# A change to a kernel

A Trainium2 kernel in raw Bass. Each change is traced through the code before it is run; then its result is given, and at the end why.

## The inputs

From the reference program:

~~~python
kernel_name = 'mk_hybrid_d1_jaxref_r8_fd46b3'
~~~

The reference program's inputs, by name, type and shape:

~~~text
L0_attn_a_X: float32 [1, 2048, 128]
L0_attn_a_Wq: float32 [4, 128, 128]
L0_attn_a_Wk: float32 [4, 128, 128]
L0_attn_a_Wv: float32 [4, 128, 128]
L0_attn_a_Wg: float32 [4, 128, 128]
L0_attn_a_Wo: float32 [4, 128, 128]
L0_attn_a_W1: float32 [4, 128, 256]
L0_attn_a_W2: float32 [4, 256, 128]
L0_attn_a_ln_scale: float32 [128]
L0_attn_a_ln_bias: float32 [128]
L0_attn_a_gn_scale: float32 [4, 128]
L0_attn_a_gn_bias: float32 [4, 128]
L0_attn_b_conv_w: float32 [128, 1, 4]
L0_attn_b_conv_b: float32 [128]
L0_attn_b_qk_w: float32 [256, 128]
L0_attn_b_v_w: float32 [256, 128]
L0_attn_b_g_w: float32 [256, 128]
L0_attn_b_g_b: float32 [256]
L0_attn_b_o_w: float32 [128, 256]
L0_attn_b_ln_g: float32 [128]
L0_attn_b_ln_b: float32 [128]
L0_attn_b_freqs: float32 [16, 16]
L0_attn_b_gamma: float32 [16, 1, 1]
L0_ffn_gate_w: float32 [8, 128]
L0_ffn_shared_gate: float32 [256, 128]
L0_ffn_shared_up: float32 [256, 128]
L0_ffn_shared_down: float32 [128, 256]
L0_ffn_r_gate: float32 [8, 256, 128]
L0_ffn_r_up: float32 [8, 256, 128]
L0_ffn_r_down: float32 [8, 128, 256]
~~~

## The kernel

This version passes the check below. Parts that the changes do not touch are left out, as marked.

~~~python
from contextlib import ExitStack
import numpy as np
import concourse.bass as bass
from concourse import mybir
ALU = mybir.AluOpType
ACT = mybir.ActivationFunctionType
AX = mybir.AxisListType
F32 = mybir.dt.float32
I32 = mybir.dt.int32
P = 128
T = 2048
NCH = T // P
D = 128
LAYERS, HEADS, DH, FA = 4, 8, 16, 256
# ... lines 15 to 23 left out
EXPERTS, FE = 8, 256
TILES = NCH + EXPERTS
# ... lines 26 to 29 left out
def routing_tables():
    earlier = (np.arange(P)[:, None] < np.arange(P)[None, :]).astype(np.float32)
    ones = np.ones((P, P), np.float32)
    rows = [EXPERTS - np.arange(EXPERTS), np.arange(TILES),
            (np.arange(EXPERTS * NCH) % NCH != 0)]
    return np.concatenate([earlier, ones] + [np.tile(r.astype(np.float32)[None], (P, 1)) for r in rows], 1)
def retention_tables():
# ... lines 37 to 41 left out
    cos, sin = np.cos(ang), np.sin(ang)
# ... lines 43 to 46 left out
    st = np.zeros((T, 2, HEADS, DH // 2, 2))
    for a, (dec, sg) in enumerate(((up, 1.0), (down, -1.0))):
# ... lines 49 to 57 left out
    dec = np.repeat((gam[head] ** P)[:, None], NCH, 1)
    dec[:, NCH - 1] = 0.0
    eye = np.eye(P, dtype=np.float32)
    small = np.concatenate([eye, causal, block, hm, dec, routing_tables()], 1).astype(np.float32)
    return rot, np.ascontiguousarray(small)
def wait(eng, sem, value):
    if isinstance(value, int) and value <= 0:
        return
    eng.wait_ge(sem, value)
def spread(ap, axis, n):
    shape = list(ap.shape)
    shape[axis] = n
    return ap.broadcast_to(shape)
def build(nc, a, outs):
    ctx = ExitStack()
    with ctx:
        def sb(name, shape, dt=F32):
            return ctx.enter_context(nc.sbuf_tensor(name, shape, dt))
        def sem(name):
            return ctx.enter_context(nc.semaphore(name))
        xin = sb("xin", [P, NCH, D])
# ... lines 79 to 81 left out
        eye, causal, block = small[:, 0:P], small[:, P:2 * P], small[:, 2 * P:3 * P]
        headmask = small[:, 3 * P:3 * P + PER_TILE]
        decay = small[:, 3 * P + PER_TILE:3 * P + PER_TILE + NCH]
        banks = ctx.enter_context(nc.psum_tensor("banks", [P, 8, 512], F32))
# ... lines 86 to 99 left out
        rows_back = nc.dram_tensor("rows_back", (T + TILES * P, D), F32).ap()
        ffn_sems = ffn_semaphores(nc, ctx)
        loaded_x = sem("loaded_x")
        loaded_small = sem("loaded_small")
        loaded_ffn = sem("loaded_ffn")
# ... lines 105 to 117 stand in the diff
        ffn(nc, 1, xin, stats, ffn_w, rows_in, rows_back, token_ids, eye, route, banks, loaded_ffn,
            ffn_sems, None, outs)
def rsqrt_steps(eng, v, y, tmp, chain, count, done, out):
    n = count + 1
    eng.tensor_scalar(y.bitcast(I32), v.bitcast(I32), -0.5, SEED, ALU.mult, ALU.add).then_inc(chain, 1)
    yield
    eng.wait_ge(chain, n)
    eng.tensor_tensor(tmp, y, y, ALU.mult).then_inc(chain, 1)
    yield
    eng.wait_ge(chain, n + 1)
    eng.tensor_tensor(tmp, tmp, v, ALU.mult).then_inc(chain, 1)
    yield
    eng.wait_ge(chain, n + 2)
    eng.scalar_tensor_tensor(out=y, in0=tmp, scalar=3 * SEED_SCALE ** 2, in1=y, op0=ALU.subtract,
                             op1=ALU.mult).then_inc(chain, 1)
    yield
    eng.wait_ge(chain, n + 3)
    eng.tensor_tensor(tmp, y, y, ALU.mult).then_inc(chain, 1)
    yield
    eng.wait_ge(chain, n + 4)
    eng.tensor_tensor(tmp, tmp, v, ALU.mult).then_inc(chain, 1)
    yield
    eng.wait_ge(chain, n + 5)
    eng.scalar_tensor_tensor(out=tmp, in0=tmp, scalar=STEP_SCALE ** 2 * 10 / 3, in1=tmp, op0=ALU.subtract,
                             op1=ALU.mult).then_inc(chain, 1)
    yield
    eng.wait_ge(chain, n + 6)
    eng.scalar_tensor_tensor(out=out, in0=tmp, scalar=5 * STEP_SCALE ** 4, in1=y, op0=ALU.add,
                             op1=ALU.mult).then_inc(done, 1)
# ... lines 147 to 150 left out
def retention(nc, a, xin, resid, out_stats, consts, small, banks, loaded_x, loaded_small, ffn_w, rows_in,
              token_ids, loaded_ffn):
    eye, causal, block, headmask, decay = consts
    ctx = ExitStack()
    with ctx:
        def sb(name, shape, dt=F32):
            return ctx.enter_context(nc.sbuf_tensor(name, shape, dt))
        def sem(name):
            return ctx.enter_context(nc.semaphore(name))
# ... lines 160 to 202 left out
        s = {n: sem(n) for n in (
# ... lines 204 to 216 left out
        HALF = HEADS // 2
# ... lines 218 to 228 left out
        with nc.Block() as blk:
# ... lines 230 to 254 left out
            def _(act):
# ... lines 256 to 265 left out
                def raw_scores(g, c):
                    wait(act, s["y_ready"], 2 * g + c - 1)
                    wait(act, s["att_ready"], 2 * g + c + 1)
                    act.activation(att[:, c, HALF:HEADS].rearrange("p (r e) n -> p r e n", e=PER_TILE),
                                   b_att[:, 2:4, c], ACT.Copy).then_inc(s["att_raw"], 1)
                def normalised(t, n0, g, last):
                    wait(act, s["nmr_ready"], t + 1)
                    wait(act, s["xzt_ready"], t)
                    for n in range(n0, n0 + 2):
                        ins = act.activation(xz[:, n], resid[:, (g % GROUPS) * 2 + n % 2], ACT.Identity,
                                             scale=rs[:, n:n + 1], bias=nmr[:, n:n + 1])
                    if last:
                        ins.then_inc(s["xz_ready"], 1)
                def step(t, u, on):
# ... lines 280 to 300 left out
                    if on(4):
# ... lines 302 to 305 left out
                        act.activation(ynT[:], b_og[:, 0:256], ACT.Identity,
                                       scale=gn[:, 0, layer(g):layer(g) + 1],
# ... lines 308 to 315 left out
                    if hi > lo:
                        wait(act, s["xzt_ready"], t + 1)
                        act.activation(xzT[:, lo:hi].rearrange("p a b -> p (a b)"),
                                       b_xv[:, lo * P:hi * P], ACT.Identity,
                                       scale=lnsb[:, 0:1], bias=lnsb[:, 1:2]).then_inc(s["xzT_sb"], 1)
                    if on(1):
# ... lines 322 to 324 left out
                        for e in range(PER_TILE):
                            ins = act.activation(qexp[:, v % 2, :, e, :], qkT[:, v, 0], ACT.Copy,
                                                 scale=headmask[:, e:e + 1])
# ... lines 328 to 384 left out
            def _(pe):
# ... lines 386 to 388 left out
                def scores(g, v, c):
# ... lines 390 to 392 left out
                    for r in range(4):
                        rows = slice(32 * r, 32 * r + 32)
# ... lines 395 to 397 left out
                def outputs(g, v, c):
# ... lines 399 to 404 left out
                    pe.matmul(out, state[:, c], qkT[:, v, 0, c], start=True, stop=False,
                              skip_group_check=True)
                    for e in range(2):
                        for q in range(4):
                            ins = pe.matmul(out[32 * q:32 * q + 32, :],
                                            ve[:, v, c, q, e].rearrange("p j d -> p (j d)"),
                                            att[:, c, 2 * q + e, :], start=False, stop=(e == 1),
                                            skip_group_check=True)
# ... lines 413 to 519 left out
            def _(dve):
# ... lines 521 to 584 left out
                def gates(g, v):
                    wait(dve, s["v_sb"], g + 1)
                    dve.scalar_tensor_tensor(
                        out=gate[:, g % GROUPS], in0=th[:, v], scalar=1.0, in1=b_xv[:, 256:512],
                        op0=ALU.add, op1=ALU.mult).then_inc(s["gate_ready"], 1)
# ... lines 590 to 607 left out
                def step(t, u, on):
# ... lines 609 to 623 left out
                    if on(4):
                        wait(dve, s["sq_ready"], t - 3)
                        dve.tensor_reduce(mv[:, 4:20, 1], sq[:].rearrange("p c (a d) -> p (c a) d", d=DH),
                                          AX.X, ALU.add).then_inc(s["var_ready"], 1)
# ... lines 628 to 637 left out
                    dve.tensor_scalar(vv[:], mv[:, :, 1], EPS, None, ALU.add).then_inc(s["rs_chain"], 1)
# ... lines 639 to 678 left out
                    if on(5):
# ... lines 680 to 682 left out
                        dve.tensor_tensor(x2, b_og[:, 0:256].rearrange("p (c d) -> p c d", c=2), x2,
                                          ALU.add).then_inc(s["yr_ready"], 1)
# ... lines 685 to 724 left out
def ffn(nc, call, x, stats, w, rows_in, rows_back, token_ids, eye, route, banks, loaded_ffn, sems, tables,
        outs):
    BLK = 4
    ctx = ExitStack()
    with ctx:
        def sb(name, shape, dt=F32):
            return ctx.enter_context(nc.sbuf_tensor(f"ffn{call}_{name}", shape, dt))
# ... lines 732 to 762 left out
        LOADS = 6
# ... lines 764 to 769 left out
        with nc.Block() as blk:
            @blk.sync
            def _(sp):
# ... lines 773 to 775 left out
                def step(t, u, k, on):
                    if on(0):
                        v = t % XT_RING
                        if t >= XT_RING:
# ... lines 780 to 787 stand in the diff
                for b in range(NCH // BLK):
                    part = slice(BLK * b, BLK * b + BLK)
                    sp.dma_start(yg[:, part], by_chunk[:, part]).then_inc(gathered[b], 16)
                if outs is not None:
                    rows = outs.rearrange("b (c p) d -> p (b c) d", p=P)
                    for b in range(NCH // BLK):
                        sp.wait_ge(s["added"], b + 1)
                        part = slice(BLK * b, BLK * b + BLK)
                        sp.dma_start(rows[:, part], x[:, part]).then_inc(s["out_stored"], 16)
                    sp.wait_ge(s["out_stored"], 16 * NCH // BLK)
            @blk.gpsimd
            def _(pool):
# ... lines 800 to 803 left out
                pool.wait_ge(loaded_ffn, 16 * LOADS)
# ... lines 805 to 816 left out
            def _(act):
                for b in range(NCH // 4):
                    act.wait_ge(s["xnT_psum"], b + 1)
                    act.activation(xnT[:, 4 * b:4 * b + 4].rearrange("p a b -> p (a b)"), banks[:, b, :],
                                   ACT.Copy).then_inc(s["xnT_ready"], 1)
                act.wait_ge(s["top_ready"], 1)
                act.activation(score[:], top_logit[:], ACT.Tanh, scale=0.5).then_inc(s["score_tanh"], 1)
# ... lines 824 to 830 left out
                def weights(t):
                    e = act.value_load(expert_of[0:1, t:t + 1], min_val=0, max_val=EXPERTS - 1)
                    wait(act, s["y_psum"], t - WT_RING + 1)
                    act.activation(wt[:, t % WT_RING, 0:ACT_COLS], w["routed"][:, bass.ds(e, 1), 0:ACT_COLS],
                                   ACT.Copy).then_inc(s["wt_ready"], 1)
                for t in range(AHEAD):
                    weights(t)
                def step(t, u, k, on):
                    if on(0):
# ... lines 840 to 842 left out
                        act.activation(xtT[:, v], banks[:, v, 0:P], ACT.Copy).then_inc(s["xtT_ready"], 1)
# ... lines 844 to 855 left out
            def _(pe):
                pe.wait_ge(loaded_ffn, 16 * LOADS)
                def transposes(b):
                    for c in range(4 * b, 4 * b + 4):
                        pe.wait_ge(s["xn_ready"], c + 1)
# ... lines 861 to 907 left out
                def step(t, u, k, on):
                    if on(0):
# ... lines 910 to 912 left out
                        pe.transpose(banks[:, v, 0:P], xt[:, t % XT_RING, 0:D], eye).then_inc(s["xt_psum"], 1)
# ... lines 914 to 924 left out
                    if on(3):
# ... lines 926 to 928 left out
                        for f in range(2):
                            ins = pe.matmul(banks[:, 4 + v, 0:P], hr[:, j % RING, f * P:f * P + P],
                                            wt[:, j % WT_RING, 2 * FE + f * D:2 * FE + f * D + D],
# ... lines 932 to 937 stand in the diff
                    ins = dve.bn_aggr(mv[:, c], stats[:, c])
                ins.then_inc(s["aggr_done"], 1)
                dve.wait_ge(s["aggr_done"], 1)
                dve.tensor_scalar(var[:], mv[:, :, 1], EPS, None, ALU.add).then_inc(s["rs_chain"], 1)
# ... lines 942 to 944 left out
                for c in range(NCH):
                    dve.tensor_scalar(xn[:, c], x[:, c], mv[:, c, 0:1], rs[:, c:c + 1],
                                      ALU.subtract, ALU.mult).then_inc(s["xn_ready"], 1)
                n = [0]
                def link(ins):
                    n[0] += 1
                    ins.then_inc(s["route_chain"], 1)
# ... lines 952 to 957 stand in the diff
                dve.tensor_reduce(top_logit[:], logits, AX.X, ALU.max).then_inc(s["top_ready"], 1)
                dve.wait_ge(s["top_ready"], 1)
                link(dve.tensor_tensor(tied[:], logits, spread(top_logit[:].unsqueeze(2), 2, EXPERTS),
                                       ALU.is_equal))
                link(dve.tensor_tensor(tied[:], tied[:], spread(rev.unsqueeze(1), 1, NCH), ALU.mult))
                link(dve.tensor_reduce(first[:], tied[:], AX.X, ALU.max))
                dve.tensor_tensor(hot[:], spread(first[:].unsqueeze(1), 1, EXPERTS),
                                  spread(rev.unsqueeze(2), 2, NCH), ALU.is_equal).then_inc(s["hot_ready"], 1)
# ... lines 966 to 971 left out
                def shared_add(b):
                    dve.wait_ge(s["shared_ready"], b + 1)
                    part = x[:, BLK * b:BLK * b + BLK]
                    dve.tensor_tensor(part, part, banks[:, 6, :].rearrange("p (c d) -> p c d", c=BLK),
                                      ALU.add).then_inc(s["shared_added"], 1)
                def scaled(b):
                    part = slice(BLK * b, BLK * b + BLK)
# ... lines 979 to 1020 left out
                def weights(t):
# ... lines 1022 to 1027 left out
                def step(t, u, k, on):
# ... lines 1029 to 1037 left out
                        wait(dve, stored[r], stored_before + j // RING * 16)
                        dve.tensor_copy(yt[:, r], banks[:, 4 + v, 0:P]).then_inc(s["yt_ready"], 1)
                    if t + AHEAD < TILES:
# ... lines 1041 to 1048 stand in the diff
                    dve.tensor_tensor(x[:, part], x[:, part], yg[:, part], ALU.add).then_inc(s["added"], 1)
                    if call == 0:
                        dve.wait_ge(s["added"], b + 1)
                        for c in range(BLK * b, BLK * b + BLK):
                            dve.bn_stats(stats[:, c], x[:, c])
# ... lines 1054 to 1066 stand in the diff
        xT = sb("xT", [P, 3 + T])
# ... lines 1068 to 1079 stand in the diff
        one = sb("one", [P, W])
# ... lines 1081 to 1133 stand in the diff
                    act.activation(xT[:, 3 + W * b:3 + W * b + W], banks[:, XT_BANKS[b], :], ACT.Copy) \
                       .then_inc(s["xT_ready"], 1)
                def convolved(b):
                    act.wait_ge(s["conv_ready"], b + 1)
                    act.activation(xc[:, W * b:W * b + W], banks[:, 0, :], ACT.Identity,
                                   bias=w["conv_b"][:, 0:1]).then_inc(s["xc_ready"], 1)
                def squares(b):
                    raw = banks[:, 2:4, :].rearrange("p a b -> p (a b)")
                    act.wait_ge(s["qk_ready"], b + 1)
                    wait(act, s["ss_ready"], b)
                    act.activation(sq[:].rearrange("p a b -> p (a b)"), raw, ACT.Square) \
                       .then_inc(s["sq_ready"], 1)
                    wait(act, s["qt_psum"], b - 1)
                    act.activation(qn[:, b % 2].rearrange("p a b -> p (a b)"), raw, ACT.Copy) \
                       .then_inc(s["raw_ready"], 1)
                def gate(b):
                    act.wait_ge(s["g_ready"], b + 1)
                    wait(act, s["m_ready"], b)
                    for f in range(HALF):
                        ins = act.activation(th[:, f], banks[:, 6 + f, :], ACT.Tanh, scale=0.5,
                                             bias=w["g_b"][:, f:f + 1])
# ... lines 1155 to 1162 stand in the diff
                transposed(2)
                transposed(3)
                squares(0)
# ... lines 1166 to 1168 left out
                for b in range(NB):
                    by_channel(b)
                    if b + 2 < NB:
                        convolved(b + 2)
                        squares(b + 2)
                    if b + 1 < NB:
                        gate(b + 1)
# ... lines 1176 to 1182 stand in the diff
                    for k in range(4):
                        at = k + W * b
                        ins = pe.matmul(banks[:, 0, :], taps[:, k], xT[:, at:at + W],
                                        start=(k == 0), stop=(k == 3))
                    ins.then_inc(s["conv_ready"], 1)
                def transposes(b):
                    pe.wait_ge(s["xn_ready"], 4 * b + 4)
                    for c in range(4):
                        ins = pe.transpose(banks[:, XT_BANKS[b], c * P:c * P + P], xn[:, 4 * b + c], eye)
                    ins.then_inc(s["xt_psum"], 1)
                def queries_keys(b):
                    pe.wait_ge(s["xc_ready"], b + 1)
                    if b == 1:
# ... lines 1196 to 1209 stand in the diff
                        ins = pe.matmul(banks[:, 6 + f, :], w["g"][:, f], xc[:, W * b:W * b + W],
                                        start=True, stop=True)
                    ins.then_inc(s["g_ready"], 1)
                def values(b):
                    wait(pe, s["m_ready"], b)
                    for f in range(HALF):
# ... lines 1216 to 1227 stand in the diff
                                               qn[:, b % 2, c, f * P:f * P + P], eye)
# ... lines 1229 to 1243 stand in the diff
                transposes(2)
                transposes(3)
                queries_keys(0)
                convolution(1)
                gates(0)
# ... lines 1249 to 1264 stand in the diff
            def _(dve):
                for c in range(NCH):
# ... lines 1267 to 1269 left out
                dve.tensor_scalar(var[:], mv[:, :, 1], EPS, None, ALU.add).then_inc(s["rs_chain"], 1)
                dve.wait_ge(s["rs_chain"], 1)
                rsqrt(dve, var[:], vy[:], vt[:], s["rs_chain"], 1, s["rs_ready"], rs[:])
                dve.wait_ge(s["rs_ready"], 1)
# ... lines 1274 to 1280 stand in the diff
                    wait(dve, s["mem_chain"], 2 * b)
                    dve.scalar_tensor_tensor(out=m[:], in0=th[:], scalar=1.0, in1=banks[:, 4:6, :],
# ... lines 1283 to 1292 stand in the diff
                                           ALU.add).then_inc(s["mem_chain"], 1)
# ... lines 1294 to 1300 stand in the diff
                    dve.wait_ge(s["sq_ready"], b + 1)
                    dve.tensor_reduce(ss[:], sq[:].rearrange("p c (a d) -> p (c a) d", d=DH), AX.X,
                                      ALU.add).then_inc(s["ss_ready"], 1)
                    dve.wait_ge(s["ss_ready"], b + 1)
                    at = (RL + 1) * b
                    dve.tensor_scalar(ss[:], ss[:], 1e-24, None, ALU.max).then_inc(s["q_chain"], 1)
                    dve.wait_ge(s["q_chain"], at + 1)
                    newton = rsqrt_steps(dve, ss[:], sy[:], st[:], s["q_chain"], at + 1, s["q_rs"], srs[:])
                    if b >= 1:
                        next(newton)
                        gated(b - 1)
# ... lines 1312 to 1320 stand in the diff
                    yield
                    for f in range(HALF):
                        summed(b, f)
                        yield
# ... lines 1325 to 1334 stand in the diff
                        ins = dve.bn_aggr(omv[:, c], ostats[:, c])
                    ins.then_inc(s["o_chain"], 1)
                    dve.wait_ge(s["o_chain"], n + 2)
                    dve.tensor_scalar(ov[:], omv[:, :, 1], EPS, None, ALU.add).then_inc(s["o_chain"], 1)
                    dve.wait_ge(s["o_chain"], n + 3)
                    for _ in rsqrt_steps(dve, ov[:], oy[:], ot[:], s["o_chain"], n + 3, s["o_rs"], ors[:]):
                        next(between, None)
# ... lines 1342 to 1356 stand in the diff
                for b in range(NB + 2):
                    if b < NB:
                        normalise(b)
                    elif b == NB:
                        gated(b - 1)
                    between = memory(b - 1) if 1 <= b <= NB else iter(())
                    if b >= 2:
# ... lines 1364 to 1385 stand in the diff
            sem("tab_" + n) for n in ("loaded", "chain", "powers", "squares", "angles", "done"))
        self.quarter = sb("quarter", [P, 1])
        self.quarter_set = sem("tab_quarter_set")
        self.links = 0
    def load(self, sp):
        a, w = self.a, self.weights
# ... lines 1392 to 1419 stand in the diff
        pool.memset(self.quarter[:], float(np.pi / 2)).then_inc(self.quarter_set, 1)
        pool.memset(self.dec[:, :, 0:1], 0.5).then_inc(self.powers, 2)
        pool.wait_ge(self.loaded, 16 * self.LOADS)
# ... lines 1423 to 1433 left out
    def double(self, eng, k):
        dec, n = self.dec, 1 << k
        eng.wait_ge(self.powers, 2 * k + 2)
        for f in range(2):
            eng.tensor_scalar(dec[:, f, n:2 * n], dec[:, f, 0:n], self.gam[:, k, f:f + 1], None,
                              ALU.mult).then_inc(self.powers, 1)
    def link(self, dve, ins):
        self.links += 1
        ins.then_inc(self.chain, 1)
        dve.wait_ge(self.chain, self.links)
    def angle(self, dve):
        cos = self.cos
        dve.wait_ge(self.loaded, 16 * self.LOADS)
        for f in range(2):
            self.link(dve, dve.tensor_scalar(cos[:, f], self.times[:], self.freqs[:, f:f + 1], None, ALU.mult))
    def whole_turns(self, dve, part):
        cos, turns = self.cos, self.turns
# ... lines 1451 to 1457 left out
    def finish(self, dve):
        cos = self.cos
        two_pi, c1 = 2 * np.pi, 6.28125
        c2 = float(np.float32(np.floor((two_pi - c1) * 2.0 ** 16) / 2.0 ** 16))
        for c in (c1, c2, float(np.float32(two_pi - c1 - c2))):
# ... lines 1463 to 1475 stand in the diff
        act.activation(self.cos[:], self.cos[:], ACT.Sin, bias=self.quarter[:, 0:1]).then_inc(self.done, 1)
NAMES = ("X", "Wq", "Wk", "Wv", "Wg", "Wo", "W1", "W2", "ln_scale", "ln_bias", "gn_scale", "gn_bias")
def kernel(**inputs):
# ... lines 1479 to 1482 left out
    arrays = {n: np.ascontiguousarray(inputs["L0_attn_a_" + n]) for n in NAMES}
    for n in ("gn_scale", "gn_bias"):
        arrays[n] = np.ascontiguousarray(arrays[n].T)
# ... lines 1486 to 1499 left out
    arrays["o_o"] = np.ascontiguousarray(b["o_w"].T.reshape(2, P, D).transpose(1, 0, 2))
    arrays["o_conv_w"] = np.ascontiguousarray(b["conv_w"].reshape(D, 4))
    arrays["o_g_b"] = np.ascontiguousarray(b["g_b"].reshape(2, P).T)
    for n in ("conv_b", "ln_g", "ln_b"):
# ... lines 1504 to 1509 stand in the diff
           for n, v in arrays.items()}
    out = nc.dram_tensor("out", (1, T, D), F32, kind="ExternalOutput").ap()
    build(nc, aps, out)
    r = run_bass_kernel_spmd(nc, [{"in_" + n: v for n, v in arrays.items()}], core_ids=[0])
    return r.results[0]["out"]
~~~

## The check

Each version is built for the chip and then run in the instruction-level simulator with its race detector on. The run must end, and the outputs must be finite and agree with the reference within bounds. A version can fail by a data race, a semaphore race, a deadlock, NaN or inf, wrong values, a read of memory that it has not written, or a refusal by the build. The simulator fills memory that was never written with NaN and refuses most reads of bytes that still belong to an earlier tile.

## Change 1, to the kernel above

~~~diff
--- before.py
+++ after.py
@@ -105,13 +105,13 @@
         retention(nc, a, xin, resid, stats, (eye, causal, block, headmask, decay), small, banks,
                   loaded_x, loaded_small, ffn_w, rows_in, token_ids, loaded_ffn)
         tabs = {"cos": sb("cos_tab", [P, 2, T]), "dec": sb("dec_tab", [P, 2, T]),
-                "rdec": sb("rdec_tab", [P, 2, T])}
+                "key_dec": sb("key_dec", [P, NCH, 2 * HEADS]), "out_dec": sb("out_dec", [P, NCH, 2 * HEADS])}
         ow = {"qk": sb("qk_sb", [P, 256]), "v": sb("v_sb", [P, 2, P]), "g": sb("g_sb", [P, 2, P]),
-              "o": sb("o_sb", [P, 2, D]), "g_b": sb("g_b_sb", [P, 2]), "conv_w": sb("conv_w_sb", [P, 4]),
+              "o": sb("o_sb", [P, 2, D]), "o_g": sb("o_g_sb", [P, 2, D]), "g_b": sb("g_b_sb", [P, 2]), "conv_w": sb("conv_w_sb", [P, 4]),
               "conv_b": sb("conv_b_sb", [P, 1]), "ln_g": sb("ln_g_sb", [P, D]),
               "ln_b": sb("ln_b_sb", [P, D])}
         with ExitStack() as scratch:
-            tables = OscillatorTables(nc, a, tabs, ow, sem, scratch)
+            tables = OscillatorTables(nc, a, tabs, ow, eye, banks, sem, scratch)
             ffn(nc, 0, xin, stats, ffn_w, rows_in, rows_back, token_ids, eye, route, banks, loaded_ffn,
                 ffn_sems, tables, None)
         oscillator(nc, a, xin, stats, eye, banks, ow, tabs, ffn_sems)
@@ -780,8 +780,6 @@
                             sp.wait_ge(stored[u], stored_before + (t - XT_RING) // RING * 16 + 16)
                         sp.dma_start(xt[:, v], rows_in[call][t * P:t * P + P, :]).then_inc(x_loaded[v], 16)
                 run(step)(sp)
-                if tables:
-                    tables.load_inverse(sp)
                 for r in range(RING):
                     sp.wait_ge(stored[r], stored_before + 16 * TILES // RING)
                 by_chunk = rows_back[0:T].rearrange("(c p) d -> p c d", p=P)
@@ -932,6 +930,8 @@
                                             start=(f == 0), stop=(f == 1))
                         ins.then_inc(s["y_psum"], 1)
                 run(step)(pe)
+                if tables:
+                    tables.by_token(pe)
             @blk.vector
             def _(dve):
                 for c in range(NCH):
@@ -952,6 +952,7 @@
                     dve.wait_ge(s["route_chain"], n[0])
                 if tables:
                     tables.angle(dve)
+                    tables.out_weights(dve)
                 rev = route["rev"]
                 logits = banks[:, 4, 0:NCH * EXPERTS].rearrange("p (c e) -> p c e", e=EXPERTS)
                 dve.wait_ge(s["logits_ready"], NCH // 4)
@@ -1041,8 +1042,8 @@
                         weights(t + AHEAD)
                 run(step)(dve)
                 if tables:
-                    tables.inverse(dve)
                     tables.finish(dve)
+                    tables.token_decays(dve)
                 for b in range(NCH // BLK):
                     part = slice(BLK * b, BLK * b + BLK)
                     dve.wait_ge(gathered[b], 16)
@@ -1054,13 +1055,13 @@
 def oscillator(nc, a, x, stats, eye, banks, w, tabs, ffn_sems):
     NB, W = 4, T // 4
     HALF = 2
-    OUT_BANKS = (1, 1, 1, 0)
+    CENTRED, SCALED = 1, 0
     XT_BANKS = (1, 4, 5, 6)
     ctx = ExitStack()
     with ctx:
         def sb(name, shape, dt=F32):
             return ctx.enter_context(nc.sbuf_tensor("osc_" + name, shape, dt))
-        cos, dec, rdec = tabs["cos"], tabs["dec"], tabs["rdec"]
+        cos, dec, key_dec, out_dec = (tabs[n] for n in ("cos", "dec", "key_dec", "out_dec"))
         mv = sb("mv", [P, NCH, 2])
         var, vy, vt, rs = (sb(n, [P, NCH]) for n in ("var", "vy", "vt", "rs"))
         xn = sb("xn", [P, NCH, D])
@@ -1068,12 +1069,11 @@
         xc = sb("xc", [P, T])
         taps = sb("taps", [P, 4, P])
         sq = sb("sq", [P, 4, 256])
-        ss, sy, st, srs = (sb(n, [P, 64]) for n in ("ss", "sy", "st", "srs"))
+        ss, sy, st, srs, ks, qs = (sb(n, [P, 64]) for n in ("ss", "sy", "st", "srs", "ks", "qs"))
         qn = sb("qn", [P, 2, 4, 256])
-        qT = sb("qT", [P, HALF, 1 + T])
+        kn = sb("kn", [P, 2, 4, 256])
         th = sb("th", [P, HALF, W])
         m = sb("m", [P, HALF, W])
-        ak = sb("ak", [P, 2, HALF, W])
         mem = sb("mem", [P, 2, HALF, W])
         qr = sb("qr", [P, 2, HALF, W])
         read = sb("read", [P, 2, HALF, W])
@@ -1081,53 +1081,27 @@
         ostats = sb("ostats", [P, 4, 6])
         omv = sb("omv", [P, 4, 2])
         ov, oy, ot, ors = (sb(n, [P, 4]) for n in ("ov", "oy", "ot", "ors"))
-        on = sb("on", [P, 2, 4, D])
         s = {n: ctx.enter_context(nc.semaphore(f"osc_{n}")) for n in (
             "edges", "aggr_done", "rs_chain", "rs_ready", "xn_ready", "xt_psum", "xT_ready",
             "taps_ready", "conv_ready", "qr_ready", "xc_ready", "qk_ready", "sq_ready", "raw_ready",
-            "ss_ready", "q_chain", "q_rs", "qn_ready",
-            "qt_psum", "qT_ready", "v_ready", "g_ready", "th_ready", "m_ready", "ak_ready", "kchain",
-            "sum_chain", "mem_chain", "read_ready", "o_ready", "o_chain", "o_rs", "on_ready", "affine", "out_ready",
+            "ss_ready", "q_chain", "q_rs", "scales_ready", "kn_ready", "qn_ready", "cos_ready", "bias_added",
+            "keys_psum", "qt_psum", "v_ready", "g_ready", "th_ready", "m_ready",
+            "keyed", "mem_chain", "read_ready", "o_ready", "o_chain", "o_rs", "out_ready",
             "halved")}
         RL = RS_LINKS
-        def affine(eng, b):
-            eng.wait_ge(s["on_ready"], b + 1)
-            row = lambda n: spread(w[n][:].unsqueeze(1), 1, 4)
-            eng.tensor_tensor(on[:, b % 2], on[:, b % 2], row("ln_g"), ALU.mult).then_inc(s["affine"], 1)
-            eng.wait_ge(s["affine"], 2 * b + 1)
-            eng.tensor_tensor(on[:, b % 2], on[:, b % 2], row("ln_b"), ALU.add).then_inc(s["affine"], 1)
         with nc.Block() as blk:
             @blk.gpsimd
             def _(pool):
                 pool.memset(xT[:, 0:3], 0.0).then_inc(s["edges"], 1)
-                pool.memset(qT[:, :, 0:1], 0.0).then_inc(s["edges"], 1)
                 pool.memset(one[:], 1.0).then_inc(s["edges"], 1)
                 pool.tensor_scalar(w["g_b"][:], w["g_b"][:], 0.5, None, ALU.mult).then_inc(s["halved"], 1)
                 for k in range(4):
                     pool.tensor_scalar(taps[:, k], eye, w["conv_w"][:, k:k + 1], None, ALU.mult) \
                         .then_inc(s["taps_ready"], 1)
-                def keys(b):
-                    pool.wait_ge(s["qT_ready"], b + 1)
-                    wait(pool, s["sum_chain"], b - 1)
-                    blk_t = slice(W * b, W * b + W)
-                    pool.tensor_tensor(ak[:, b % 2], cos[:, :, blk_t], qT[:, :, blk_t], ALU.add) \
-                        .then_inc(s["kchain"], 1)
-                    pool.wait_ge(s["kchain"], b + 1)
-                    pool.tensor_tensor(ak[:, b % 2], ak[:, b % 2], dec[:, :, blk_t], ALU.mult) \
-                        .then_inc(s["ak_ready"], 1)
-                    wait(pool, s["read_ready"], b - 1)
-                    pool.tensor_tensor(qr[:, b % 2], rdec[:, :, blk_t],
-                                       qT[:, :, 1 + W * b:1 + W * b + W], ALU.mult) \
-                        .then_inc(s["qr_ready"], 1)
-                for b in range(NB + 2):
-                    if b < NB:
-                        keys(b)
-                    if 2 <= b <= NB:
-                        affine(pool, b - 2)
                 clear_ffn_semaphores(pool, ffn_sems)
             @blk.scalar
             def _(act):
-                act.wait_ge(s["edges"], 3)
+                act.wait_ge(s["edges"], 2)
                 act.wait_ge(s["halved"], 1)
                 def transposed(b):
                     act.wait_ge(s["xt_psum"], b + 1)
@@ -1155,8 +1129,8 @@
                     ins.then_inc(s["th_ready"], 1)
                 def by_channel(b):
                     act.wait_ge(s["qt_psum"], b + 1)
-                    act.activation(qT[:, :, 1 + W * b:1 + W * b + W], banks[:, 2:4, :], ACT.Copy) \
-                       .then_inc(s["qT_ready"], 1)
+                    wait(act, s["read_ready"], b - 1)
+                    act.activation(qr[:, b % 2], banks[:, 2:4, :], ACT.Copy).then_inc(s["qr_ready"], 1)
                 transposed(0)
                 transposed(1)
                 convolved(0)
@@ -1176,7 +1150,7 @@
             @blk.tensor
             def _(pe):
                 pe.wait_ge(s["taps_ready"], 4)
-                pe.wait_ge(s["edges"], 3)
+                pe.wait_ge(s["edges"], 2)
                 def convolution(b):
                     pe.wait_ge(s["xT_ready"], b + 1)
                     wait(pe, s["xc_ready"], b)
@@ -1196,14 +1170,14 @@
                         pe.wait_ge(s["sq_ready"], 1)
                         pe.wait_ge(s["raw_ready"], 1)
                     elif b > 1:
-                        pe.wait_ge(s["qT_ready"], b - 1)
+                        pe.wait_ge(s["qr_ready"], b - 1)
                     for c in range(4):
                         at = W * b + c * P
                         ins = pe.matmul(banks[:, 2 + c // 2, (c % 2) * 256:(c % 2) * 256 + 256],
                                         xc[:, at:at + P], w["qk"][:], start=True, stop=True)
                     ins.then_inc(s["qk_ready"], 1)
                 def gates(b):
-                    wait(pe, s["th_ready"], b)
+                    wait(pe, s["keyed"], b)
                     if b == 0:
                         pe.wait_ge(s["xT_ready"], NB)
                     for f in range(HALF):
@@ -1216,12 +1190,29 @@
                         ins = pe.matmul(banks[:, 4 + f, :], w["v"][:, f], xc[:, W * b:W * b + W],
                                         start=True, stop=True)
                     ins.then_inc(s["v_ready"], 1)
+                def keys_by_channel(b):
+                    pe.wait_ge(s["th_ready"], b + 1)
+                    pe.wait_ge(s["cos_ready"], b + 1)
+                    for f in range(HALF):
+                        pe.matmul(banks[:, 6 + f, :], eye, cos[:, f, W * b:W * b + W], start=True, stop=False,
+                                  skip_group_check=True)
+                    pe.wait_ge(s["kn_ready"], b + 1)
+                    for f in range(HALF):
+                        out, chs = banks[:, 6 + f, :], slice(f * P, f * P + P)
+                        if b >= 1:
+                            pe.matmul(out[:, 0:1], kn[:, (b - 1) % 2, 3, chs], eye[:, P - 1:P], start=False,
+                                      stop=False, skip_group_check=True)
+                        for c in range(4):
+                            n = P if c < 3 else P - 1
+                            ins = pe.matmul(out[:, 1 + c * P:1 + c * P + n], kn[:, b % 2, c, chs], eye[:, 0:n],
+                                            start=False, stop=(c == 3), skip_group_check=True)
+                    ins.then_inc(s["keys_psum"], 1)
                 def by_channel(b):
                     pe.wait_ge(s["qn_ready"], b + 1)
                     pe.wait_ge(s["sq_ready"], min(b + 2, NB))
                     pe.wait_ge(s["raw_ready"], min(b + 2, NB))
                     if b == NB - 1:
-                        pe.wait_ge(s["qT_ready"], b)
+                        pe.wait_ge(s["qr_ready"], b)
                     for f in range(HALF):
                         for c in range(4):
                             ins = pe.transpose(banks[:, 2 + f, c * P:c * P + P],
@@ -1229,15 +1220,15 @@
                     ins.then_inc(s["qt_psum"], 1)
                 def out(b):
                     pe.wait_ge(s["read_ready"], b + 1)
-                    if b < NB - 1:
-                        wait(pe, s["on_ready"], b)
-                    else:
+                    wait(pe, s["out_ready"], b)
+                    if b == 0:
                         pe.wait_ge(s["xc_ready"], NB)
-                    for c in range(4):
-                        for f in range(HALF):
-                            ins = pe.matmul(banks[:, OUT_BANKS[b], c * P:c * P + P], read[:, b % 2, f, c * P:c * P + P],
-                                            w["o"][:, f], start=(f == 0), stop=(f == 1))
-                    ins.then_inc(s["o_ready"], 1)
+                    for bank, weights in ((CENTRED, w["o"]), (SCALED, w["o_g"])):
+                        for c in range(4):
+                            for f in range(HALF):
+                                ins = pe.matmul(banks[:, bank, c * P:c * P + P], read[:, b % 2, f, c * P:c * P + P],
+                                                weights[:, f], start=(f == 0), stop=(f == 1))
+                        ins.then_inc(s["o_ready"], 1)
                 transposes(0)
                 transposes(1)
                 convolution(0)
@@ -1249,16 +1240,15 @@
                 queries_keys(1)
                 values(0)
                 for b in range(NB):
+                    keys_by_channel(b)
                     by_channel(b)
                     if b + 2 < NB:
                         convolution(b + 2)
-                    if b + 1 < NB:
-                        gates(b + 1)
-                    if b + 2 < NB:
                         queries_keys(b + 2)
                     if b >= 1:
                         out(b - 1)
                     if b + 1 < NB:
+                        gates(b + 1)
                         values(b + 1)
                 out(NB - 1)
             @blk.vector
@@ -1274,7 +1264,16 @@
                 for c in range(NCH):
                     dve.tensor_scalar(xn[:, c], x[:, c], mv[:, c, 0:1], rs[:, c:c + 1],
                                       ALU.subtract, ALU.mult).then_inc(s["xn_ready"], 1)
-                dve.wait_ge(s["edges"], 3)
+                dve.wait_ge(s["edges"], 2)
+                for b in range(NB):
+                    part = x[:, 4 * b:4 * b + 4]
+                    dve.wait_ge(s["xn_ready"], 4 * b + 4)
+                    dve.tensor_tensor(part, part, spread(w["ln_b"][:].unsqueeze(1), 1, 4), ALU.add) \
+                       .then_inc(s["bias_added"], 1)
+                for b in range(NB):
+                    blk_t = slice(W * b, W * b + W)
+                    dve.tensor_tensor(cos[:, :, blk_t], cos[:, :, blk_t], dec[:, :, blk_t], ALU.mult) \
+                       .then_inc(s["cos_ready"], 1)
                 def gated(b):
                     dve.wait_ge(s["th_ready"], b + 1)
                     dve.wait_ge(s["v_ready"], b + 1)
@@ -1283,10 +1282,10 @@
                                              op0=ALU.add, op1=ALU.mult).then_inc(s["m_ready"], 1)
                 def keyed(b):
                     dve.wait_ge(s["m_ready"], b + 1)
-                    dve.wait_ge(s["ak_ready"], b + 1)
-                    dve.tensor_tensor(m[:], m[:], ak[:, b % 2], ALU.mult).then_inc(s["sum_chain"], 1)
+                    dve.wait_ge(s["keys_psum"], b + 1)
+                    dve.tensor_tensor(m[:], m[:], banks[:, 6:8, :], ALU.mult).then_inc(s["keyed"], 1)
                 def summed(b, f):
-                    dve.wait_ge(s["sum_chain"], b + 1)
+                    dve.wait_ge(s["keyed"], b + 1)
                     wait(dve, s["mem_chain"], 2 * b)
                     first = 0.0 if b == 0 else mem[:, (b - 1) % 2, f, W - 1:W]
                     dve.tensor_tensor_scan(mem[:, b % 2, f], one[:], m[:, f], first, ALU.mult,
@@ -1294,7 +1293,7 @@
                 def read_out(b):
                     dve.wait_ge(s["mem_chain"], 2 * b + 2)
                     dve.wait_ge(s["qr_ready"], b + 1)
-                    wait(dve, s["o_ready"], b - 1)
+                    wait(dve, s["o_ready"], 2 * (b - 1))
                     dve.tensor_tensor(read[:, b % 2], mem[:, b % 2], qr[:, b % 2], ALU.mult) \
                        .then_inc(s["read_ready"], 1)
                 def normalise(b):
@@ -1312,9 +1311,19 @@
                     for _ in newton:
                         pass
                     dve.wait_ge(s["q_rs"], b + 1)
+                    chunks = slice(4 * b, 4 * b + 4)
+                    for scale, table in ((ks, key_dec), (qs, out_dec)):
+                        dve.tensor_tensor(scale[:], srs[:], table[:, chunks].rearrange("p c h -> p (c h)"),
+                                          ALU.mult).then_inc(s["scales_ready"], 1)
                     dve.wait_ge(s["raw_ready"], b + 1)
+                    wait(dve, s["keys_psum"], b)
                     heads = qn[:, b % 2].rearrange("p c (a d) -> p (c a) d", d=DH)
-                    dve.tensor_tensor(heads, heads, spread(srs[:].unsqueeze(2), 2, DH), ALU.mult) \
+                    dve.wait_ge(s["scales_ready"], 2 * b + 1)
+                    dve.tensor_tensor(kn[:, b % 2].rearrange("p c (a d) -> p (c a) d", d=DH), heads,
+                                      spread(ks[:].unsqueeze(2), 2, DH), ALU.mult).then_inc(s["kn_ready"], 1)
+                    dve.wait_ge(s["scales_ready"], 2 * b + 2)
+                    dve.wait_ge(s["kn_ready"], b + 1)
+                    dve.tensor_tensor(heads, heads, spread(qs[:].unsqueeze(2), 2, DH), ALU.mult) \
                        .then_inc(s["qn_ready"], 1)
                 def memory(b):
                     keyed(b)
@@ -1325,10 +1334,10 @@
                     read_out(b)
                     yield
                 def norm_out(b, between):
-                    dve.wait_ge(s["o_ready"], b + 1)
+                    dve.wait_ge(s["o_ready"], 2 * b + 1)
                     n = (RL + 3) * b
                     for c in range(4):
-                        ins = dve.bn_stats(ostats[:, c], banks[:, OUT_BANKS[b], c * P:c * P + P])
+                        ins = dve.bn_stats(ostats[:, c], banks[:, CENTRED, c * P:c * P + P])
                     ins.then_inc(s["o_chain"], 1)
                     dve.wait_ge(s["o_chain"], n + 1)
                     for c in range(4):
@@ -1342,15 +1351,13 @@
                     for _ in between:
                         pass
                     dve.wait_ge(s["o_rs"], b + 1)
-                    wait(dve, s["out_ready"], b - 1)
+                    dve.wait_ge(s["o_ready"], 2 * b + 2)
+                    dve.wait_ge(s["bias_added"], b + 1)
                     for c in range(4):
-                        ins = dve.tensor_scalar(on[:, b % 2, c], banks[:, OUT_BANKS[b], c * P:c * P + P],
-                                                omv[:, c, 0:1], ors[:, c:c + 1], ALU.subtract, ALU.mult)
-                    ins.then_inc(s["on_ready"], 1)
-                def add_out(b):
-                    dve.wait_ge(s["affine"], 2 * b + 2)
-                    part = x[:, 4 * b:4 * b + 4]
-                    dve.tensor_tensor(part, part, on[:, b % 2], ALU.add).then_inc(s["out_ready"], 1)
+                        ins = dve.scalar_tensor_tensor(out=x[:, 4 * b + c], in0=banks[:, SCALED, c * P:c * P + P],
+                                                       scalar=ors[:, c:c + 1], in1=x[:, 4 * b + c],
+                                                       op0=ALU.mult, op1=ALU.add)
+                    ins.then_inc(s["out_ready"], 1)
                     dve.wait_ge(s["out_ready"], b + 1)
                     for c in range(4 * b, 4 * b + 4):
                         dve.bn_stats(stats[:, c], x[:, c])
@@ -1364,22 +1371,17 @@
                         norm_out(b - 2, between)
                     for _ in between:
                         pass
-                    if 3 <= b <= NB:
-                        add_out(b - 3)
-                add_out(NB - 2)
-                affine(dve, NB - 1)
-                add_out(NB - 1)
 class OscillatorTables:
-    def __init__(self, nc, a, tabs, weights, sem, scratch):
-        self.nc, self.a, self.weights = nc, a, weights
-        self.cos, self.dec, self.rdec = tabs["cos"], tabs["dec"], tabs["rdec"]
+    def __init__(self, nc, a, tabs, weights, eye, banks, sem, scratch):
+        self.nc, self.a, self.weights, self.eye = nc, a, weights, eye
+        self.cos, self.dec, self.key_dec, self.out_dec = (tabs[n] for n in ("cos", "dec", "key_dec", "out_dec"))
+        self.bank = banks[:, 7, 0:NCH * 2 * HEADS].rearrange("p (c h) -> p c h", h=2 * HEADS)
         def sb(name, shape):
             return scratch.enter_context(nc.sbuf_tensor(name, shape, F32))
         self.times, self.turns = sb("times", [P, T]), sb("turns", [P, 2, T])
-        self.flat = sb("flat", [P, 256])
-        self.rows = [nc.dram_tensor(f"power_rows{n}", (16, T), F32).ap() for n in range(2)]
-        self.rows_out, self.flat_in, self.inverted, self.inverse_out, self.spread_in = (
-            sem("tab_" + n) for n in ("rows_out", "flat_in", "inverted", "inverse_out", "spread_in"))
+        self.out_mean = sb("out_mean", [P, 2])
+        self.gam_row = sb("gam_row", [P, 2 * HEADS])
+        self.token_psum = sem("tab_token_psum")
         self.freqs = sb("freqs_sb", [P, 2])
         self.gam = sb("gam_sb", [P, 12, 2])
         self.loaded, self.chain, self.powers, self.squares, self.angles, self.done = (
@@ -1392,28 +1394,14 @@
         sp.dma_start(self.times[:], a["times"].partition_broadcast(P)).then_inc(self.loaded, 16)
         sp.dma_start(self.freqs[:], a["freqs"]).then_inc(self.loaded, 16)
         sp.dma_start(self.gam[:, 0], a["gamma"]).then_inc(self.loaded, 16)
+        sp.dma_start(self.gam_row[:], a["gamma_row"].partition_broadcast(P)).then_inc(self.loaded, 16)
         for n in ("qk", "v", "g", "o", "conv_w", "g_b"):
             sp.dma_start(w[n][:], a["o_" + n]).then_inc(self.loaded, 16)
         sp.dma_start(w["conv_b"][:], a["o_conv_b"].rearrange("(p o) -> p o", o=1)) \
           .then_inc(self.loaded, 16)
         for n in ("ln_g", "ln_b"):
             sp.dma_start(w[n][:], a["o_" + n].partition_broadcast(P)).then_inc(self.loaded, 16)
-        sp.wait_ge(self.powers, 24)
-        for f in range(2):
-            sp.dma_start(self.rows[0][8 * f:8 * f + 8, :], self.dec[0:P:DH, f, :]).then_inc(self.rows_out, 16)
-        sp.wait_ge(self.rows_out, 32)
-        sp.dma_start(self.flat[:], self.rows[0].rearrange("h (b t) -> (h b) t", t=256)) \
-          .then_inc(self.flat_in, 16)
-    def load_inverse(self, sp):
-        sp.wait_ge(self.inverted, 2)
-        sp.dma_start(self.rows[1].rearrange("h (b t) -> (h b) t", t=256), self.flat[:]) \
-          .then_inc(self.inverse_out, 16)
-        sp.wait_ge(self.inverse_out, 16)
-        for f in range(2):
-            for h in range(8):
-                sp.dma_start(self.rdec[DH * h:DH * h + DH, f, :],
-                             self.rows[1][8 * f + h, :].partition_broadcast(DH)).then_inc(self.spread_in, 16)
-    LOADS = 12
+    LOADS = 13
     DOUBLINGS, BY_POOL = 11, 9
     def decays(self, pool):
         gam = self.gam
@@ -1463,13 +1451,24 @@
             self.link(dve, dve.scalar_tensor_tensor(out=cos[:], in0=self.turns[:], scalar=-c, in1=cos[:],
                                                     op0=ALU.mult, op1=ALU.add))
         dve.tensor_scalar(cos[:], cos[:], 1.570796, -4.712388, ALU.min, ALU.max).then_inc(self.angles, 1)
-        dve.wait_ge(self.spread_in, 16 * 16)
-    def inverse(self, dve):
-        flat = self.flat
-        dve.wait_ge(self.flat_in, 16)
-        dve.tensor_scalar(flat[:], flat[:], 2.0, 1e-6, ALU.mult, ALU.add).then_inc(self.inverted, 1)
-        dve.wait_ge(self.inverted, 1)
-        dve.reciprocal(flat[:], flat[:]).then_inc(self.inverted, 1)
+    def by_token(self, pe):
+        pe.wait_ge(self.powers, 24)
+        for c in range(NCH):
+            for f in range(2):
+                ins = pe.matmul(self.bank[:, c, HEADS * f:HEADS * f + HEADS], self.dec[:, f, c * P:c * P + P],
+                                self.eye[:, 0:P:DH], start=True, stop=True)
+        ins.then_inc(self.token_psum, 1)
+    def token_decays(self, dve):
+        dve.wait_ge(self.token_psum, 1)
+        dve.tensor_tensor(self.key_dec[:], self.bank, spread(self.gam_row[:].unsqueeze(1), 1, NCH), ALU.mult)
+        self.link(dve, dve.tensor_scalar(self.out_dec[:], self.bank, 2.0, 1e-6, ALU.mult, ALU.add))
+        dve.reciprocal(self.out_dec[:], self.out_dec[:])
+    def out_weights(self, dve):
+        o, o_g = self.weights["o"], self.weights["o_g"]
+        self.link(dve, dve.tensor_reduce(self.out_mean[:], o[:], AX.X, ALU.add))
+        self.link(dve, dve.scalar_tensor_tensor(out=o[:], in0=spread(self.out_mean[:].unsqueeze(2), 2, D),
+                                                scalar=-1.0 / D, in1=o[:], op0=ALU.mult, op1=ALU.add))
+        dve.tensor_tensor(o_g[:], o[:], spread(self.weights["ln_g"][:].unsqueeze(1), 1, 2), ALU.mult)
     def sine(self, act):
         act.wait_ge(self.angles, 1)
         act.wait_ge(self.quarter_set, 1)
@@ -1504,6 +1503,7 @@
         arrays["o_" + n] = b[n]
     arrays["freqs"] = np.ascontiguousarray(b["freqs"].reshape(2, P).T)
     arrays["gamma"] = np.ascontiguousarray(np.repeat(b["gamma"].reshape(-1), DH).reshape(2, P).T)
+    arrays["gamma_row"] = np.ascontiguousarray(b["gamma"].reshape(-1))
     arrays["token_ids"] = np.arange(T + TILES * P, dtype=np.int32).reshape(-1, P).T.copy()
     arrays["times"] = np.arange(T, dtype=np.float32)
     aps = {n: nc.dram_tensor("in_" + n, v.shape, mybir.dt.from_np(v.dtype), kind="ExternalInput").ap()
~~~

### Trace

1. Hunks in order.
- build: `rdec` replaced by `key_dec`, `out_dec` [P,16,16]; `o_g` added; `eye`, `banks` passed to the tables.
- ffn: sync loses `load_inverse`; PE gains `by_token` (bank 7); DVE gains `out_weights` and `token_decays`, loses `inverse`.
- oscillator: outputs go to banks 1 (CENTRED) and 0 (SCALED). `qT`, `ak`, `on` go; `kn`, `ks`, `qs` come. Pool loses `keys` and `affine`, and `edges` counts 2. ACT writes `qr`. PE gains `keys_by_channel` on banks 6 and 7 and moves `gates`. DVE gains the bias and cosine products and writes x directly.
- OscillatorTables: DRAM round trip removed, `gamma_row` added, LOADS 13. Host: `gamma_row` array.

2. Loads. times, freqs, gamma and gamma_row make 4; qk, v, g, o, conv_w, g_b bring 10; conv_b 11; ln_g, ln_b 13. That matches `LOADS = 13`. `angle` waits 16*13 on DVE before `out_weights` reads `o` and `ln_g`.

3. `out_weights`. The sum over D goes to `out_mean` [P,2]; `o` becomes o − sum/D; `o_g` = o·ln_g. Each of the first two steps goes through `link`, which waits on `chain`, so the dependent reads are ordered. `self.links` counts in emission order on DVE, and the later links of `finish` and `token_decays` continue it. The last write, `o_g`, carries no increment; its reader is PE in the next Block.

4. Does the Block boundary complete such writes? The same question holds for `key_dec` and the final `reciprocal`. Lines after the Block are not printed as a barrier. The printed facts are that oscillator pool work starts with no wait, `pool.memset(xT[:, 0:3], 0.0)`, in SBUF taken after ffn's buffers were released, and ffn ends with un-incremented `dve.bn_stats(stats[:, c], x[:, c])` whose result oscillator reads. Both need a completing Block end. In addition, `o_g` and `key_dec` are followed by many DVE waits on later work. No concrete gap shows.

5. `by_token`. lhsT is dec [128 channels, 128 tokens], rhs `eye[:, 0:P:DH]` is [128, 8], so the output is [128 tokens, 8]: columns 8f..8f+7 of chunk c, 256 fp32 in all, within bank 7. Each `start=True` clears the bank's bits but not its data, and no column is accumulated, so the 32 groups do not harm each other (the Trainium skill's PSUM page says only bits are cleared). `powers` totals 2 + 2·11 = 24, so `wait_ge(powers, 24)` means every doubling. The doublings' places are partly left out, but the removed `inverse` on DVE depended on 24 as well, at the same place after `run(step)`. So DVE issues its share before `token_decays`, and no cycle forms.

6. Other users of bank 7 in ffn, if any, are left out. Printed ones are banks 0..3, 4+v, 4 and 6. `by_token` stands after all PE steps and DVE reads it after `token_psum`. The printed lines show no clash.

7. `token_decays`. `key_dec` = dec[τ]·gamma = dec[τ+1], since the table doubles from 0.5 by powers of gamma. The old key at t was (cos[t] + q[t−1])·dec[t]; token τ = t−1 needs dec[τ+1]. Agreed. `out_dec` = 1/(2·dec + 1e-6), the old inverse. `out_dec` is linked before `reciprocal` reads it. One PSUM input each: legal.

8. `keys_by_channel`. eye·cos covers 512 columns with start, overwriting. Then kn chunks add at 1+128c, with n = 128,128,128,127: the last covers 385..511. For b ≥ 1 column 0 takes token 127 of the previous block's chunk 3 through `eye[:, P - 1:P]`. For b = 0 column 0 has cos only, like the old zero column. The bits are set by the eye·cos matmul, so the others accumulate; nothing else starts a group in banks 6 or 7 meanwhile. The cosine product by dec is guarded by `cos_ready`.

9. Is kn overwritten too early? `normalise(2)` writes kn[0], which block 1's column 0 reads. It does `wait(dve, s["keys_psum"], b)` with b = 2, after block 1's keys. Closed. The in-place qn write waits `kn_ready`; `ks` and `qs` are guarded by `scales_ready` 2b+1 and 2b+2.

10. Banks 6 and 7: tanh reads end at `th_ready` b+1, which PE waits on before keys. `gates(b+1)` waits `keyed` b+1, after DVE has read the keys. Ordered.

11. Deadlock, first trips. DVE `normalise(0)` gives kn_ready 1, qn_ready 1. PE keys(0) needs th_ready 1, cos_ready 1, kn_ready 1. DVE `normalise(1)` does gated(0), then waits keys_psum 1, met. memory(0) gives keyed 1; read_out(0) needs qr_ready 1, from ACT after PE by_channel(0), whose sq_ready 2 and raw_ready 2 come from the pre-loop squares. PE then does queries_keys(2) on qr_ready 1, gates(1) on keyed 1, values(1) on m_ready 1. All are met.

12. Middle trip. DVE normalise(2) needs th_ready 2 (gates(1)) and keys_psum 2 (PE trip 1: th_ready 2, kn_ready 2). norm_out(0) waits o_ready 1: out(0) stands before gates(2), with read_ready 1 and xc_ready 4 from ACT's convolved(3), whose conv(3) precedes it. ACT squares(3) needs ss_ready 3, given early in normalise(2). gates(2) needs keyed 2, from memory(1) inside norm_out(0), after out(0). No cycle, thanks to `gates` standing after `out`.

13. Last trips. by_channel(3) waits qr_ready 3, from ACT after qt_psum 3 and read_ready 1. out(2) needs read_ready 3 and out_ready 2, from norm_out(1) in DVE trip 3, whose o_ready 4 came from out(1). out(3) needs read_ready 4 and out_ready 3; DVE trip 5 then sees o_ready 7 and 8. Ends.

14. Slots. read[0] is rewritten by read_out(2) after o_ready 2, both output sets of block 0. qr[0] is rewritten by ACT at b = 2 after read_ready 1. Bank 1 is read by `bn_stats` while PE writes bank 0: different banks. out(b) waits out_ready b, after both banks' readers. Bank 0's convolutions end at xc_ready 4, waited by out(0).

15. Values. Centred weights make the mean zero, so rs·(centred·ln_g) + x + ln_b equals the old affine. x gets ln_b only after `xn_ready` 4b+4, and norm_out waits `bias_added` b+1.

16. Pool now reaches `clear_ffn_semaphores` early, without the former waits. All ffn waits lie in the previous Block and the next user is call 1, so this rests on the Block end of step 4. Space shrinks: about 46 KB per partition goes and about 12 KB comes.

17. Weighing: no printed fault. The riskiest new access is kn of the previous block read by PE beside DVE's rewrite, closed by `wait(dve, s["keys_psum"], b)`; the remaining risk is the early clear and possible unseen bank 7 users. A pass is forecast.

Verdict before the run: it passes the check (chance of passing: 82 in 100).

### Result

The version passed the check. It also gave the right result on a Trainium2 chip.

## Why change 1 passed

A near version failed with a data race:

~~~text
RaceCondition: Single-core race (core 0)
WRITE(xin) without proper synchronization with prior op READ(xin) which is DVE instruction #1403, but this WRITE is only synchronized with DVE instructions through #1402.
[cut]
~~~

From that version to this one:

~~~diff
--- before.py
+++ after.py
@@ -1268,4 +1268,5 @@
                 for b in range(NB):
                     part = x[:, 4 * b:4 * b + 4]
+                    dve.wait_ge(s["xn_ready"], 4 * b + 4)
                     dve.tensor_tensor(part, part, spread(w["ln_b"][:].unsqueeze(1), 1, 4), ALU.add) \
                        .then_inc(s["bias_added"], 1)
@@ -1322,4 +1323,5 @@
                                       spread(ks[:].unsqueeze(2), 2, DH), ALU.mult).then_inc(s["kn_ready"], 1)
                     dve.wait_ge(s["scales_ready"], 2 * b + 2)
+                    dve.wait_ge(s["kn_ready"], b + 1)
                     dve.tensor_tensor(heads, heads, spread(qs[:].unsqueeze(2), 2, DH), ALU.mult) \
                        .then_inc(s["qn_ready"], 1)
~~~

The easiest place to break is the new early bias add. It writes `part = x[:, 4 * b:4 * b + 4]` in place, on DVE, just after 16 DVE instructions that read `x[:, c]` to make `xn`. The line that keeps it right is `dve.wait_ge(s["xn_ready"], 4 * b + 4)`: each `xn` instruction increments `xn_ready` by 1, so the add of b = 0 waits for 4 and that of b = 3 for 16.

The near version lacked that wait. Its run reported a WRITE(xin) not ordered after READ(xin) by DVE #1403, with synchronization reaching only #1402. The message does not name the pair. Likely #1402 ends the rsqrt, covered by `dve.wait_ge(s["rs_ready"], 1)`, and #1403 is the first `xn` read. The rule comes from the message: program order on DVE does not by itself order a write after an earlier read.

The near version also lacked `dve.wait_ge(s["kn_ready"], b + 1)`, before the in-place scaling of `heads` that the `kn` product still reads. The same pattern stands there, but the printed message does not reach it, so that pair alone is not run. The VectorE page measures stale reads after writes, not this write after read; whether the near version would harm a chip is not run.

The trace in hindsight. Step 15 decided it: x gets `ln_b` only after `xn_ready` 4b+4. Step 9 closed the second missing wait, `kn_ready`. Step 17 ranked the cross-engine reuse of `kn` as riskiest, while the near run broke on DVE's own write of x; both were closed by their lines. Recounted: 13 loads, `powers` 24, 256 columns in bank 7, `o_ready` 7 and 8 in the last trip. Steps 4 and 16 inferred that the Block end completes earlier work, step 5 inferred the doublings' place, step 6 had possible unseen users of bank 7, and step 11 relied on a `squares(1)` call that is left out. The pass settles these for the simulator, and the correct chip result agrees.

To carry over. When a change moves an in-place update next to same-engine instructions that read the old values, check for a wait that covers those reads or an explicit drain, here the waits `xn_ready` 4b+4 and `kn_ready` b+1; the race detector does not take program order on DVE as enough.
